# A change to a kernel

A Trainium2 kernel in raw Bass. Each change is traced through the code before it is run; then its result is given, and at the end why.

## The inputs

From the reference program:

~~~python
kernel_name = 'mk_xattn_ffn_d1_seqx_r4_7d4b97'
~~~

The reference program's inputs, by name, type and shape:

~~~text
x: float32 [4, 1024, 256]
ctx_1024: float32 [4, 77, 256]
mask_BxS2_bk0: bool [4, 77]
L0_xattn_Wq: float32 [256, 256]
L0_xattn_bq: float32 [256]
L0_xattn_Wk: float32 [256, 256]
L0_xattn_bk: float32 [256]
L0_xattn_Wv: float32 [256, 256]
L0_xattn_bv: float32 [256]
L0_xattn_Wo: float32 [256, 256]
L0_xattn_bo: float32 [256]
L0_ffn_Wr: float32 [256, 8]
L0_ffn_W1: float32 [8, 256, 1024]
L0_ffn_W2: float32 [8, 1024, 256]
~~~

## The kernel

This version passes the check below. Parts that the changes do not touch are left out, as marked.

~~~python
from contextlib import ExitStack
import numpy as np
import concourse.bass as bass
from concourse import mybir
from concourse.alu_op_type import AluOpType as ALU
F32 = mybir.dt.float32
BF16 = mybir.dt.bfloat16
I32 = mybir.dt.int32
U8 = mybir.dt.uint8
ACT = mybir.ActivationFunctionType
AX = mybir.AxisListType
P = 128
B, S, D = 4, 1024, 256
H = 16
DH = D // H
SK = 77
E, FF = 8, 1024
TOK = B * S
CAP = int(1.25 * TOK / E)
KD = D // P
HH = H // KD
TPG = 4
GT = TPG * P
NG = TOK // GT
GPB = S // GT
FC = FF // P
# ... lines 27 to 33 left out
QUARTER = 32
HALF = 64
# ... lines 36 to 43 stand in the diff
        return
    eng.wait_ge(sem, value)
def pipeline(step):
# ... lines 47 to 53 stand in the diff
    return n + 1 if n + 1 < E else None
def skipped_too(c, tiles):
    return 1 if c < tiles - 1 else SC - tiles + 1
def xattn_moe(nc, x, ctxT, mask, wqT, bq, wkT, bk, wvT, bv, woT, bo, wr, w1, w2, out):
    ctx = ExitStack()
    with ctx:
        def sb(name, shape, dt=F32):
            return ctx.enter_context(nc.sbuf_tensor(name, shape, dt))
        def sem(name):
            return ctx.enter_context(nc.semaphore(name))
        slots_dram = nc.dram_tensor("slot_rows", (E * CAP, ROW), F32, kind="Internal").ap()
        strips_dram = nc.dram_tensor("strips", (2, ROUNDS, P, GT), F32, kind="Internal").ap()
        ident = sb("ident", [P, P])
        ident16 = sb("ident16", [P, P], BF16)
        before = sb("before", [P, P], BF16)
        ones = sb("ones", [P, P], BF16)
# ... lines 70 to 77 left out
        wq_sb = sb("wq_sb", [P, KD, D])
# ... lines 79 to 81 left out
        wr_sb = sb("wr_sb", [P, KD, QUARTER])
# ... lines 83 to 96 left out
        mask_key = sb("mask_key", [SK, B])
        x_sb = sb("x_sb", [P, TOK // P, D])
        kT = sb("kT", [P, KD, B * SK])
# ... lines 100 to 106 stand in the diff
        max_nat = sb("max_nat", [P, TPG, P], BF16)
        maxT = sb("maxT", [P, GT], BF16)
        shared = sb("shared", [P, 2 * 4 * GT + ROUNDS * GT])
        attn_mem = sb("attn_mem", [P, 3, KD, GT])
# ... lines 111 to 113 left out
        averager = sb("averager", [P, P])
        bo_col = sb("bo_col", [P, KD])
        wowr_sb = sb("wowr_sb", [P, KD, QUARTER])
        lg_bias = sb("lg_bias", [P, 1])
        uT = sb("uT", [P, NG, P])
# ... lines 119 to 127 left out
        lgT = sb("lgT", [P, P])
# ... lines 129 to 150 left out
        attnU = shared[:, 2 * 4 * GT:].rearrange("p (r n) -> p r n", r=ROUNDS)
        attn_nat = xn
# ... lines 153 to 159 left out
        attnC = [attn_mem[:, i, :, :] for i in range(2)]
# ... lines 161 to 169 left out
        tps = ctx.enter_context(nc.psum_tensor("tps", [P, 4, 512], F32))
        nat = ctx.enter_context(nc.psum_tensor("nat", [P, 2, 512], F32))
        wk = [ctx.enter_context(nc.psum_tensor(f"wk{i}", [P, 512], F32)) for i in range(2)]
# ... lines 173 to 176 left out
        def nat_heads(g, k):
            return nat_banks(g, k).rearrange("p s (i n) -> p (s i) n", i=2)[:, :, 0:2 * SK].rearrange("p g (r k) -> p g r k", r=2)
        k_loaded = sem("k_loaded")
        v_loaded = sem("v_loaded")
# ... lines 181 to 186 stand in the diff
        packed = [sem(f"packed{i}") for i in range(2)]
# ... lines 188 to 200 left out
        router_zeroed = sem("router_zeroed")
# ... lines 202 to 216 left out
        rstd1_ready = sem("rstd1_ready")
# ... lines 218 to 224 stand in the diff
        rowmax_ready = sem("rowmax_ready")
# ... lines 226 to 230 left out
        probsT_ready = sem("probsT_ready")
        attn_ps = sem("attn_ps")
        attnU_ready = sem("attnU_ready")
# ... lines 234 to 236 left out
        x1_ready = sem("x1_ready")
# ... lines 238 to 247 left out
        u_ps = sem("u_ps")
        u_ready = sem("u_ready")
# ... lines 250 to 252 left out
        attn_nat_ready = sem("attn_nat_ready")
        attn_back_ps = sem("attn_back_ps")
        attn_back_ready = sem("attn_back_ready")
        lgT_ps = sem("lgT_ps")
        lgT_ready = sem("lgT_ready")
# ... lines 258 to 260 left out
        logits_ready = sem("logits_ready")
# ... lines 262 to 267 left out
        posm_ready = sem("posm_ready")
# ... lines 269 to 287 left out
        out_rows = out.rearrange("b s d -> (b s) d")
# ... lines 289 to 295 stand in the diff
        def group(g, j=0, n=TPG):
# ... lines 297 to 306 left out
        def _(sp):
            def load_x(g):
                sp.dma_start(x_sb[:, group(g), :], x_tiles[:, group(g), :]).then_inc(x_loaded[g], 16)
            sp.sem_inc(base_stored, 16)
            load_x(0)
# ... lines 312 to 325 stand in the diff
            sp.dma_start(slots_dram.rearrange("(p s) r -> p s r", p=P),
                         zeros[:, None, :].broadcast_to([P, E * CAP // P, ROW])).then_inc(slots_zeroed, 16)
            def load_weights(n):
                sp.dma_start(w1_sb[n % 2][:, :, :], w1[n].rearrange("(k p) f -> p k f", p=P)).then_inc(w_loaded[n % 2], 16)
                sp.dma_start(w2_sb[n % 2][:, :, :], w2[n].rearrange("(c p) d -> p c d", p=P)).then_inc(w_loaded[n % 2], 16)
# ... lines 331 to 352 left out
            def store_base(g):
                wait(sp, base_ready, g + 2)
                sp.dma_start(out_tiles[:, group(g), :], base[:, :, :]).then_inc(base_stored, 16)
            def load_slots(n):
# ... lines 357 to 363 stand in the diff
                    load_weights(1)
                if has(r):
                    spread(r)
                if has(o) and o > 0:
                    store_base(o - 1)
                if has(c):
                    for k in range(ROUNDS):
                        gather_sums(c, k)
                        store_strips(c, k)
                        pack_strips(c, k)
# ... lines 374 to 388 left out
        def _(pool):
# ... lines 390 to 414 left out
            def first_rstd(g):
                wait(pool, moments1, g + 1)
                wait(pool, std1_ready, g)
                inverse_std(var1, y1, yy1, rstd1, rstd1_step, mv1, 5 * g).then_inc(rstd1_ready, 1)
                wait(pool, rstd1_ready, g + 1)
                pool.tensor_tensor(std1[:, group(g)], var1[:, :], rstd1[:, :], ALU.mult).then_inc(std1_ready, 1)
            def first_norm(g):
                wait(pool, rstd1_ready, g + 1)
                wait(pool, xnT_ps, KD * g)
                for j in range(TPG):
                    last = pool.tensor_scalar(xn[:, j:j + 1, :], x_sb[:, group(g, j, 1), :], mv1[:, j, 0:1], rstd1[:, j:j + 1],
                                              ALU.subtract, ALU.mult)
                last.then_inc(xn_ready, 1)
            def add_output_bias(g):
                wait(pool, xn_ready, g + 1)
                pool.tensor_tensor(x_sb[:, group(g), :], x_sb[:, group(g), :],
                                   bo_sb[:, None, :].broadcast_to([P, TPG, D]), ALU.add).then_inc(xb_ready, 1)
# ... lines 432 to 438 left out
            def base_scales(g):
                r = rows[g % 2]
                wait(pool, base_ready, g + 1)
                pool.tensor_scalar(drop[:, :], keep[g % 2][:, :], 1.0, None, ALU.subtract).then_inc(base_step, 1)
                wait(pool, base_step, 2 * g + 1)
                pool.tensor_tensor(drs[:, :], drop[:, :], r[:, :, RSTD], ALU.mult).then_inc(base_step, 1)
                wait(pool, base_step, 2 * g + 2)
                pool.tensor_scalar(scale_b[:, :], drs[:, :], -1.0, 1.0, ALU.mult, ALU.add)
                pool.tensor_tensor(shift_b[:, :], drs[:, :], r[:, :, MEAN], ALU.mult).then_inc(scales_ready, 1)
            def rows_without_expert(g):
                wait(pool, scales_ready, g + 2)
                wait(pool, base_stored, 16 * g + 16)
                for j in range(TPG):
                    last = pool.tensor_scalar(base[:, j, :], rows[g % 2][:, j, 0:D], scale_b[:, j:j + 1], shift_b[:, j:j + 1],
                                              ALU.mult, ALU.add)
                last.then_inc(base_ready, 1)
            def dispatch(g):
                wait(pool, route_ready, g + 1)
                for j in range(TPG):
                    pool.indirect_dma_start(slots_dram, bass.IndirectOffsetOnAxis(ap=slot[g % 2][:, j:j + 1], axis=0),
                                            rows[g % 2][:, j, :], None, bounds_check=E * CAP - 1,
                                            oob_is_err=False).then_inc(rows_sent[g % 2], 16)
# ... lines 461 to 466 stand in the diff
                for b in range(first, end):
                    for m in range(KD):
# ... lines 469 to 475 stand in the diff
                    pool.affine_select(out=before[:, :], in_=before[:, :], compare_op=ALU.is_gt, fill=0.0,
# ... lines 477 to 483 left out
                    pool.memset(wowr_sb[:, :, :], 0.0)
# ... lines 485 to 519 stand in the diff
            base_scales(LAST)
            rows_without_expert(LAST)
            pool.wait_ge(base_stored, 16 * (NG + 1))
# ... lines 523 to 535 left out
        def _(act):
# ... lines 537 to 539 left out
            act.dma_start(mask_u8[:, :], mask.rearrange("(a b) k -> a (b k)", a=1).broadcast_to([P, B * SK])).then_inc(mask_loaded, 16)
            act.dma_start(wv_sb[:, :, :], wvT.rearrange("(k p) n -> p k n", p=P)).then_inc(v_loaded, 16)
# ... lines 542 to 550 stand in the diff
                act.activation(qT[g % 2][:, m, :], wk[1][:, :], ACT.Identity, bias=bq_sb[:, m:m + 1]).then_inc(q_ready, 1)
            def copy_maxT(g):
                wait(act, maxT_ps, g + 1)
                act.copy(maxT[:, :], nat[:, 0, :]).then_inc(maxT_ready, 1)
            def exponentials(g, r):
                for i in range(2):
                    wait(act, scoresT_ps, 2 * (ROUNDS * g + r) + i + 1)
                    act.activation(probsT[0:SK, r % 2, 2 * i:2 * i + 2, :], tps[0:SK, 2 * i:2 * i + 2, :], ACT.Exp,
                                   bias=mask_key[:, g // GPB:g // GPB + 1]).then_inc(probsT_ready, 1)
            def copy_attn(g, r):
# ... lines 561 to 611 stand in the diff
                    copy_maxT(n)
                    copy_attn(c, 3)
            pipeline(step)
# ... lines 615 to 622 left out
# ... lines 623 to 629 stand in the diff
            def copy_tT_slots(n):
                for k in range(KD):
                    wait(act, tT_slots_ps, 3 * n + k + 1)
                    act.copy(tT_slots[n % 2][:, k, 0:4 * P], nat[:, k, :]).then_inc(tT_slots_ready, 1)
# ... lines 634 to 658 left out
        def _(dve):
# ... lines 660 to 724 left out
            def first_norm(g):
                wait(dve, rstd1_ready, g + 1)
                wait(dve, xnT_ps, KD * g)
                for j in range(TPG):
                    last = dve.tensor_scalar(xn[:, j:j + 1, :], x_sb[:, group(g, j, 1), :], mv1[:, j, 0:1], rstd1[:, j:j + 1],
                                             ALU.subtract, ALU.mult)
                last.then_inc(xn_ready, 1)
            def row_maxima(g, k):
                j, m = k // KD, k % KD
                wait(dve, nat_ps, 2 * TPG * g + k + 1)
                if k == 0:
                    wait(dve, pieces_ready, g)
                dve.tensor_reduce(rowmax[:, j, :, m, :], nat_heads(g, k), AX.X, ALU.max).then_inc(rowmax_ready, 1)
# ... lines 738 to 753 left out
            def invert_sums(g):
                wait(dve, sums_loaded, 16 * ROUNDS * (g + 1))
                wait(dve, recip_spread, SPREADS * g)
                dve.reciprocal(rsum[:, :], sums[:, :]).then_inc(rsum_ready, 1)
            def normalise_attn(g):
                wait(dve, recip_spread, SPREADS * (g + 1))
                wait(dve, packed[g % 2], 16 * ROUNDS * (g // 2 + 1))
# ... lines 761 to 769 stand in the diff
                dve.tensor_copy(recip[:, 0, :], wk[0][:, :]).then_inc(woT_ready, 1)
            def keep_router_products():
                dve.wait_ge(wowr_ps, 1)
                dve.wait_ge(consts_set, 1)
                dve.tensor_copy(wowr_sb[:, :, 0:E], wk[0][:, 0:KD * E].rearrange("p (m e) -> p m e", m=KD)).then_inc(wowr_ready, 1)
                dve.tensor_copy(lg_bias[:, :], wk[0][:, QUARTER:QUARTER + 1]).then_inc(wowr_ready, 1)
            def normalise_strip(r):
                m, par = r // 2, r % 2
                bank = nat[:, r % 2, :].rearrange("p (t q x) -> p t q x", t=TPG, q=4)
                wait(dve, strips_ps, r + 1)
                wait(dve, attn_nat_ready, r)
                dve.reciprocal(sums_nat[:, :, :], bank[:, :, :, DH]).then_inc(sums_step, 1)
                wait(dve, sums_step, r + 1)
                dve.tensor_tensor(attn_nat[:, :, m * P + par * HALF:m * P + (par + 1) * HALF].rearrange("p t (q d) -> p t q d", q=4),
                                  bank[:, :, :, 0:DH], sums_nat[:, :, :, None].broadcast_to([P, TPG, 4, DH]), ALU.mult
# ... lines 785 to 795 stand in the diff
                    wait(dve, rows_free, g + 1)
                    wait(dve, base_ready, g)
                wait(dve, proj_ps, 2 * g + h + 1)
                dve.tensor_tensor(rows[g % 2][:, 2 * h:2 * h + 2, 0:D], projected(g, h).rearrange("p (t d) -> p t d", t=2),
                                  x_sb[:, group(g, 2 * h, 2), :], ALU.add).then_inc(x1_ready, 1)
            def second_stats(g, h):
                wait(dve, x1_ready, 2 * g + h + 1)
                for j in range(2 * h, 2 * h + 2):
                    last = dve.bn_stats(bn2[:, j, :], rows[g % 2][:, j, 0:D])
                last.then_inc(bn2_done, 1)
            def second_moments(g):
                wait(dve, bn2_done, 2 * (g + 1))
                wait(dve, rstd2_step, 8 * g)
                for j in range(TPG):
                    last = dve.bn_aggr(mv2[:, j, :], bn2[:, j, :])
                last.then_inc(moments2, 1)
# ... lines 812 to 857 left out
            def gate(g):
                r = rows[g % 2]
                wait(dve, lexp_ready, g + 1)
                dve.tensor_reduce(esum[:, :], lexp[:, :, :], AX.X, ALU.add).then_inc(gate_step, 1)
                wait(dve, gate_step, 2 * g + 1)
                dve.reciprocal(pmax[:, :], esum[:, :]).then_inc(gate_step, 1)
# ... lines 864 to 870 stand in the diff
                    find_valid_key()
# ... lines 872 to 880 stand in the diff
                    row_maxima(0, 1)
# ... lines 882 to 915 stand in the diff
                    row_maxima(n, 7)
# ... lines 917 to 926 left out
            pipeline(step)
            masked_positions(LAST - 2)
            place(LAST - 2)
            invert_sums(LAST - 1)
# ... lines 931 to 962 stand in the diff
# ... lines 963 to 1021 left out
        def _(pe):
# ... lines 1023 to 1034 left out
            def values(first):
# ... lines 1036 to 1038 left out
                for b in range(first, first + 2):
                    for k in range(KD):
                        last = pe.matmul(nat[0:SK, b // 2, (b % 2) * D:(b % 2 + 1) * D], ctx_sb[:, k, b * SK:(b + 1) * SK],
# ... lines 1042 to 1095 stand in the diff
                        last = pe.transpose(wk[0][:, at:at + P], wo_sb[:, m, k * P:(k + 1) * P], ident[:, :])
                last.then_inc(woT_ps, 1)
            def router_products():
                pe.wait_ge(woT_ready, 1)
                for m in range(KD):
                    for k in range(KD):
                        at = (m * KD + k) * P
# ... lines 1103 to 1132 left out
            def scores(g, r):
# ... lines 1134 to 1141 left out
                for q in range(4):
                    of = slice(q * QUARTER, (q + 1) * QUARTER)
                    pe.matmul(tps[0:SK, q, :], minus_piece[of, r, :], maxT[of, :], start=True, stop=False)
                for q in range(4):
                    of = slice(q * QUARTER, (q + 1) * QUARTER)
                    last = pe.matmul(tps[0:SK, q, :], kblk[of, b, m, (q % 2) * 2 + par, :], qT[g % 2][of, m, :],
# ... lines 1148 to 1185 stand in the diff
                                     start=True, stop=True)
                last.then_inc(attn_ps, 1)
            def transpose_strips(r):
# ... lines 1189 to 1194 stand in the diff
                    last = pe.transpose(nat[:, r % 2, j * P:(j + 1) * P], attnU[:, r, j * P:(j + 1) * P], ident[:, :])
                last.then_inc(strips_ps, 1)
# ... lines 1197 to 1205 stand in the diff
                    wait(pe, attn_back_ready, KD)
                if g < LAST - 1:
# ... lines 1208 to 1221 stand in the diff
                for j in range(2):
                    for m in range(KD):
                        at = (2 * h + j) * P
# ... lines 1225 to 1232 stand in the diff
                    wait(pe, attn_back_ready, KD)
# ... lines 1234 to 1243 stand in the diff
                                         attnC[g % 2][:, m, j * P:(j + 1) * P], start=(m == 0), stop=(m == KD - 1))
                last.then_inc(lgT_ps, 1)
# ... lines 1246 to 1253 stand in the diff
                wait(pe, onehot_ready, g + 1)
                wait(pe, taken_ready, g + 1)
                if g < LAST - 1:
                    wait(pe, x1_ready, 2 * g + 2)
# ... lines 1258 to 1260 left out
                for j in range(TPG):
                    pe.matmul(wk[0][:, j * E:(j + 1) * E], ones[:, :], taken[:, :], start=False, stop=False)
                for j in range(1, TPG):
                    for i in range(j):
# ... lines 1265 to 1354 stand in the diff
                wait(pe, t_slots_ready, n + 1)
# ... lines 1356 to 1363 left out
            def pair_hidden(n):
                for quarter in range(4):
                    for f in range(2):
                        at = 2 * quarter + f
# ... lines 1368 to 1437 left out
~~~

## The check

Each version is built for the chip and then run in the instruction-level simulator with its race detector on. The run must end, and the outputs must be finite and agree with the reference within bounds. A version can fail by a data race, a semaphore race, a deadlock, NaN or inf, wrong values, a read of memory that it has not written, or a refusal by the build. The simulator fills memory that was never written with NaN and refuses most reads of bytes that still belong to an earlier tile. The race detector takes semaphore waits and drains, with what follows from them, as order. Queue order serves between TensorE's matmuls and transposes, except in the row-tile case below; on another engine it does not order a compute instruction's write after an earlier compute instruction's read, whatever the distance. It also counts as data races, when nothing orders them, two engines on one PSUM bank and 32-partition quadrant, reads included; two matmuls from different row tiles of one tiling mode into one bank and quadrant; and two Pool instructions in which different Q7 cores both read or both write the same 16 partitions, the cores being counted from each operand's start partition. A wait on an engine's compute instruction covers its earlier compute instructions. Most reads of SBUF or PSUM bytes last written under another tensor's name are refused, padding included.

## Change 1, to the kernel above

~~~diff
--- before.py
+++ after.py
@@ -36,8 +36,8 @@
 ROUNDS = 4
 PIECES = 3
 WARM = 14
-KEEP_WARM = 44
-EARLY = 3
+KEEP_WARM = 24
+EARLY = 4
 LAST = NG - 1
 def wait(eng, sem, value):
     if value <= 0:
@@ -47,7 +47,7 @@
     def at(g):
         return g if 0 <= g < NG else None
     for g in range(-3, LAST):
-        step(at(g + 3), at(g + 2), at(g + 1), at(g), at(g - 1), at(g - 2))
+        step(at(g + 4), at(g + 3), at(g + 2), at(g + 1), at(g), at(g - 1), at(g - 2))
 def has(g):
     return g is not None
 def next_expert(n):
@@ -100,7 +100,7 @@
         kblk = sb("kblk", [P, B, KD, 4, SK])
         v_ones = sb("v_ones", [SK, B, H, 2 * DH])
         xn = sb("xn", [P, TPG, D])
-        xnT = sb("xnT", [P, KD, GT])
+        xnT = [sb(f"xnT{i}", [P, KD, GT]) for i in range(2)]
         qT = [sb(f"qT{i}", [P, KD, GT]) for i in range(2)]
         rowmax = sb("rowmax", [P, TPG, 4, KD, 2])
         rest1 = sb("rest1", [P, TPG, 4, KD, 2])
@@ -181,6 +181,7 @@
         mask_loaded = sem("mask_loaded")
         mask_k_loaded = sem("mask_k_loaded")
         wq_loaded = sem("wq_loaded")
+        wr_loaded = sem("wr_loaded")
         w_attn_loaded = sem("w_attn_loaded")
         x_loaded = [sem(f"x_loaded{g}") for g in range(NG)]
         strip_stored = [sem(f"strip_stored{r}") for r in range(ROUNDS)]
@@ -218,7 +219,7 @@
         xn_ready = sem("xn_ready")
         xb_ready = sem("xb_ready")
         xnT_ps = sem("xnT_ps")
-        xnT_ready = sem("xnT_ready")
+        xnT_ready = [sem(f"xnT_ready{k}") for k in range(KD)]
         q_ps = sem("q_ps")
         q_ready = sem("q_ready")
         nat_ps = sem("nat_ps")
@@ -289,7 +290,7 @@
         out_tiles = out_rows.rearrange("(t p) d -> p t d", p=P)
         wo_parts = woT.rearrange("(m g r d) n -> m r g d n", m=KD, g=4, r=2)
         WQ_LOADS = 2
-        ATTN_W_LOADS = 8
+        ATTN_W_LOADS = 7
         K_LOADS = 3
         V_LOADS = 2
         SPREADS = 16 * KD * TPG
@@ -312,14 +313,14 @@
             sp.dma_start(wq_sb[:, :, :], wqT.rearrange("(k p) n -> p k n", p=P)).then_inc(wq_loaded, 16)
             sp.dma_start(bq_sb[:, :], bq[:, :]).then_inc(wq_loaded, 16)
             load_x(1)
+            sp.wait_ge(router_zeroed, 1)
+            sp.dma_start(wr_sb[:, :, 0:E], wr.rearrange("(k p) e -> p k e", p=P)).then_inc(wr_loaded, 16)
             for m in range(KD):
                 for par in range(2):
                     sp.dma_start(wo_sb[par * HALF:(par + 1) * HALF, m, :], wo_parts[m, par]).then_inc(w_attn_loaded, 16)
             sp.dma_start(bo_sb[:, :], bo.rearrange("(a n) -> a n", a=1).broadcast_to([P, D])).then_inc(w_attn_loaded, 16)
             for k in range(KD):
                 sp.dma_start(bo_col[:, k:k + 1], bo[k * P:(k + 1) * P].rearrange("(p a) -> p a", a=1)).then_inc(w_attn_loaded, 16)
-            sp.wait_ge(router_zeroed, 1)
-            sp.dma_start(wr_sb[:, :, 0:E], wr.rearrange("(k p) e -> p k e", p=P)).then_inc(w_attn_loaded, 16)
             for g in range(2, NG):
                 load_x(g)
             sp.wait_ge(consts_set, 1)
@@ -357,7 +358,7 @@
                 wait(sp, y_ready, SC * (n - 1))
                 sp.dma_start(srow[n % 2], slots_dram[n * CAP:(n + 1) * CAP, :].rearrange("(s p) r -> p s r", p=P)
                              ).then_inc(srow_loaded[n % 2], 16)
-            def step(l, a, n, c, r, o):
+            def step(m, l, a, n, c, r, o):
                 if c == 1:
                     load_weights(0)
                 if c == 2:
@@ -461,6 +462,10 @@
             def free_rows(g):
                 wait(pool, rows_sent[g % 2], 16 * TPG * (g // 2 + 1))
                 pool.sem_inc(rows_free, 1)
+            def rows_kept(g):
+                base_scales(g)
+                rows_without_expert(g)
+                free_rows(g)
             def prepare_keys(first, end):
                 pool.wait_ge(picks_ready, 1)
                 pool.wait_ge(keys_ready, 1)
@@ -469,7 +474,7 @@
                         pool.tensor_tensor(kblk[:, b, m, :, :],
                                            kT[:, m, b * SK:(b + 1) * SK][:, None, :].broadcast_to([P, 4, SK]),
                                            headmask[:, :][:, :, None].broadcast_to([P, 4, SK]), ALU.mult).then_inc(kblk_ready, 1)
-            def step(l, a, n, c, r, o):
+            def step(m, l, a, n, c, r, o):
                 if l == 0:
                     pool.memset(ones[:, :], 1.0).then_inc(ones_set, 1)
                     pool.memset(max_nat[:, :, :], 0.0).then_inc(max_zeroed, 1)
@@ -485,35 +490,40 @@
                     pool.memset(zeros[:, :], 0.0).then_inc(consts_set, 1)
                 if has(o):
                     second_rstd(o)
-                if has(l):
-                    first_rstd(l)
+                if has(o) and o > 0:
+                    rows_kept(o - 1)
                 if l == 0:
+                    first_rstd(0)
                     prepare_keys(0, 1)
                 if l == 1:
+                    first_rstd(1)
                     prepare_keys(1, B)
                     pool.wait_ge(w_attn_loaded, 16 * ATTN_W_LOADS)
                     add_output_bias(0)
-                if has(l) and l >= EARLY:
-                    first_norm(l)
+                    add_output_bias(1)
+                if l == 2:
+                    first_rstd(2)
+                if l == 3:
+                    add_output_bias(2)
+                    first_rstd(3)
+                    add_output_bias(3)
+                if c is not None and has(m):
+                    first_rstd(m)
                 if has(o):
                     if o == 0:
                         pool.wait_ge(slots_zeroed, 16)
                     dispatch(o)
-                if has(l) and l > 0:
-                    add_output_bias(l)
-                if has(o):
-                    base_scales(o)
-                    rows_without_expert(o)
-                    free_rows(o)
+                if c is not None and has(m):
+                    first_norm(m)
+                    add_output_bias(m)
             pipeline(step)
             second_rstd(LAST - 2)
+            rows_kept(LAST - 3)
             dispatch(LAST - 2)
-            base_scales(LAST - 2)
-            rows_without_expert(LAST - 2)
-            free_rows(LAST - 2)
+            rows_kept(LAST - 2)
             second_rstd(LAST - 1)
+            dispatch(LAST - 1)
             second_rstd(LAST)
-            dispatch(LAST - 1)
             dispatch(LAST)
             base_scales(LAST - 1)
             rows_without_expert(LAST - 1)
@@ -542,9 +552,9 @@
             act.dma_start(bv_sb[:, :], bv.rearrange("(a n) -> a n", a=1).broadcast_to([P, D])).then_inc(v_loaded, 16)
             for b in range(B):
                 act.dma_start(mask_k8[:, b:b + 1], mask[b].rearrange("(k a) -> k a", a=1)).then_inc(mask_k_loaded, 16)
-            def copy_xnT(g, k):
-                wait(act, xnT_ps, KD * g + k + 1)
-                act.copy(xnT[:, k, :], wk[1 - k][:, :]).then_inc(xnT_ready, 1)
+            def copy_xnT(g):
+                wait(act, xnT_ps, KD * g + 1)
+                act.copy(xnT[g % 2][:, 0, :], wk[1][:, :]).then_inc(xnT_ready[0], 1)
             def bias_query(g, m):
                 wait(act, wq_loaded, 16 * WQ_LOADS)
                 wait(act, q_ps, KD * g + m + 1)
@@ -561,51 +571,46 @@
                 wait(act, attn_ps, ROUNDS * g + r + 1)
                 wait(act, strip_stored[r], 16 * g)
                 wait(act, sums_loaded, 16 * ROUNDS * g)
-                act.copy(attnU[:, r, :], wk[r % 2 if g < LAST else 0][:, :]).then_inc(attnU_ready, 1)
-            def copy_u(g):
-                wait(act, u_ps, g + 1)
-                act.copy(uT[:, g, :], wk[0 if g == 0 else 1][:, 0:P]).then_inc(u_ready, 1)
+                act.copy(attnU[:, r, :], wk[1 if r == 3 and g < LAST else 0][:, :]).then_inc(attnU_ready, 1)
+            def of_attn(g):
+                if g < LAST - 1:
+                    return wk[1][:, 0:P]
+                return nat[:, 0, 0:P] if g < LAST else tps[:, 2, 0:P]
             def bias_logits(g):
                 wait(act, lgT_ps, g + 1)
                 if g == 0:
                     act.wait_ge(wowr_ready, 2)
-                act.activation(lgT[:, :], wk[1][:, 0:P] if g < LAST else tps[:, 2, 0:P], ACT.Identity, bias=lg_bias[:, 0:1]).then_inc(lgT_ready, 1)
+                act.activation(lgT[:, :], of_attn(g), ACT.Identity, bias=lg_bias[:, 0:1]).then_inc(lgT_ready, 1)
             def exp_logits(g):
                 wait(act, lsc_ready, g + 1)
                 act.activation(lexp[:, :, :], lsc[:, :, :], ACT.Exp).then_inc(lexp_ready, 1)
-            def step(l, a, n, c, r, o):
+            def step(m, l, a, n, c, r, o):
                 if a == 0:
-                    copy_xnT(0, 0)
-                    copy_xnT(0, 1)
+                    copy_xnT(0)
                     bias_query(0, 0)
                 if n == 0:
                     bias_query(0, 1)
-                    copy_u(0)
-                    copy_xnT(1, 0)
-                    copy_xnT(1, 1)
+                    copy_xnT(1)
                     copy_maxT(0)
                     bias_query(1, 0)
-                    copy_u(1)
                 if has(c):
                     if c == 0:
                         act.wait_ge(mask_ready, 1)
                     exponentials(c, 0)
                     bias_query(n, 1)
                     copy_attn(c, 0)
-                    if has(a):
-                        copy_xnT(a, 0)
                     exponentials(c, 1)
-                    if has(a):
-                        copy_xnT(a, 1)
+                    if c == 0:
+                        copy_xnT(2)
                     if has(o):
                         exp_logits(o)
+                    if has(a):
+                        bias_query(a, 0)
                     copy_attn(c, 1)
                     exponentials(c, 2)
-                    if has(a):
-                        bias_query(a, 0)
+                    if has(l):
+                        copy_xnT(l)
                     copy_attn(c, 2)
-                    if has(a):
-                        copy_u(a)
                     exponentials(c, 3)
                     if has(r):
                         bias_logits(r)
@@ -623,7 +628,7 @@
             bias_logits(LAST - 1)
             copy_attn(LAST, 3)
             act.wait_ge(attn_back_ps, 2)
-            act.copy(attnC[LAST % 2][:, 1, :], nat[:, 1, :]).then_inc(attn_back_ready, 1)
+            act.copy(attnC[LAST % 2][:, 1, :], nat[:, 0, :]).then_inc(attn_back_ready, 1)
             bias_logits(LAST)
             exp_logits(LAST - 1)
             exp_logits(LAST)
@@ -761,9 +766,15 @@
                 for m in range(KD):
                     dve.tensor_tensor(attnC[g % 2][:, m, :], attnC[g % 2][:, m, :], recip[:, m, :], ALU.mult
                                       ).then_inc(attn_ready, 1)
+            def copy_xnT(g):
+                wait(dve, xnT_ps, KD * g + KD)
+                dve.tensor_copy(xnT[g % 2][:, 1, :], wk[0][:, :]).then_inc(xnT_ready[1], 1)
+            def copy_u(g):
+                wait(dve, u_ps, g + 1)
+                dve.tensor_copy(uT[:, g, :], wk[0][:, 0:P]).then_inc(u_ready, 1)
             def centre_router():
                 dve.wait_ge(averages_ps, 1)
-                dve.tensor_tensor(wr_sb[:, :, 0:E], wr_sb[:, :, 0:E], nat[:, 0, None, 2 * SK:2 * SK + E].broadcast_to([P, KD, E]),
+                dve.tensor_tensor(wr_sb[:, :, 0:E], wr_sb[:, :, 0:E], nat[:, 1, None, 0:E].broadcast_to([P, KD, E]),
                                   ALU.subtract).then_inc(wr_ready, 1)
             def keep_output_weights():
                 dve.wait_ge(woT_ps, 1)
@@ -785,11 +796,13 @@
                                   ).then_inc(attn_nat_ready, 1)
             def copy_first_back():
                 dve.wait_ge(attn_back_ps, 1)
-                dve.tensor_copy(attnC[LAST % 2][:, 0, :], nat[:, 0, :]).then_inc(attn_back_ready, 1)
+                dve.tensor_copy(attnC[LAST % 2][:, 0, :], nat[:, 1, :]).then_inc(attn_back_ready, 1)
             def projected(g, h):
                 if g < LAST - 1:
                     return wk[0][:, :]
-                return wk[1][:, :] if g < LAST else tps[:, h, :]
+                if g < LAST:
+                    return tps[:, 3, :] if h else wk[1][:, :]
+                return tps[:, h, :]
             def add_residual(g, h):
                 if h == 0:
                     wait(dve, xb_ready, g + 1)
@@ -864,7 +877,7 @@
                 dve.tensor_copy(r[:, :, TOKEN], token_no[:, group(g)])
                 wait(dve, gate_step, 2 * g + 2)
                 dve.tensor_tensor(r[:, :, GATE], pmax[:, :], keep[g % 2][:, :], ALU.mult).then_inc(route_ready, 1)
-            def step(l, a, n, c, r, o):
+            def step(m, l, a, n, c, r, o):
                 if l == 0:
                     prepare_picks()
                     first_moments(0)
@@ -872,9 +885,12 @@
                     scale_keys()
                     first_norm(0)
                     replace_masked_keys()
+                    copy_xnT(0)
+                    centre_router()
                     bias_values(0)
                 if l == 1:
                     first_moments(1)
+                    copy_u(0)
                     prepare_mask()
                 if n == 0:
                     row_maxima(0, 0)
@@ -882,34 +898,46 @@
                     first_norm(1)
                     for k in range(2, 2 * TPG):
                         row_maxima(0, k)
-                    centre_router()
                     split_maxima(0)
+                    copy_xnT(1)
                     bias_values(2)
                     first_moments(2)
                 if has(c):
                     if has(o):
                         masked_positions(o)
                         place(o)
-                    if a == 2:
+                    if c == 0:
                         first_norm(2)
+                        first_moments(3)
                     if has(r):
                         invert_sums(r)
                     row_maxima(n, 0)
+                    if c == 0:
+                        copy_u(1)
+                        copy_xnT(2)
                     if has(o):
                         scale_logits(o)
-                    if has(l):
-                        first_moments(l)
                     row_maxima(n, 1)
+                    if c == 0:
+                        first_norm(3)
+                    if has(m):
+                        first_moments(m)
                     row_maxima(n, 2)
                     if has(o):
                         gate(o)
+                    if c == 0:
+                        copy_u(2)
+                    if has(l):
+                        copy_xnT(l)
                     row_maxima(n, 3)
-                    row_maxima(n, 4)
                     if has(r):
                         normalise_attn(r)
-                    else:
+                    row_maxima(n, 4)
+                    row_maxima(n, 5)
+                    if has(l):
+                        copy_u(l)
+                    if not has(r):
                         keep_output_weights()
-                    row_maxima(n, 5)
                     row_maxima(n, 6)
                     if has(r):
                         add_residual(r, 0)
@@ -931,32 +959,32 @@
             scale_logits(LAST - 2)
             gate(LAST - 2)
             normalise_strip(0)
+            normalise_attn(LAST - 1)
             normalise_strip(1)
             copy_first_back()
-            normalise_attn(LAST - 1)
             add_residual(LAST - 1, 0)
             normalise_strip(2)
             take_logits(LAST - 1)
             normalise_strip(3)
+            second_stats(LAST - 1, 0)
+            add_residual(LAST - 1, 1)
+            second_stats(LAST - 1, 1)
+            second_moments(LAST - 1)
             choose(LAST - 1)
-            add_residual(LAST - 1, 1)
             masked_positions(LAST - 1)
             place(LAST - 1)
-            second_stats(LAST - 1, 0)
-            second_stats(LAST - 1, 1)
-            second_moments(LAST - 1)
             add_residual(LAST, 0)
             second_stats(LAST, 0)
             scale_logits(LAST - 1)
             take_logits(LAST)
+            gate(LAST - 1)
             add_residual(LAST, 1)
             second_stats(LAST, 1)
-            gate(LAST - 1)
             second_moments(LAST)
             choose(LAST)
             masked_positions(LAST)
+            place(LAST)
             scale_logits(LAST)
-            place(LAST)
             gate(LAST)
             def normalise_slots(n):
                 r = srow[n % 2]
@@ -1042,54 +1070,61 @@
                                          wv_sb[:, k, :], start=(k == 0), stop=(k == KD - 1))
                     if b % 2:
                         last.then_inc(v_ps, 1)
-            def transpose_xn(g, k, n, c):
+            def transpose_xn(g, k, a, c):
                 wait(pe, xn_ready, g + 1)
                 if g == 0:
                     wait(pe, kT_ready, KD)
                 elif k == 0:
-                    wait(pe, q_ready, KD * n + KD)
-                elif has(c):
-                    wait(pe, attnU_ready, ROUNDS * c + 1)
+                    wait(pe, q_ready, KD * (g - 1) + (1 if has(c) else KD))
+                    if g == 2:
+                        wait(pe, q_ready, KD * 1 + KD)
+                elif g == 1:
+                    wait(pe, u_ready, 1)
+                elif c == 0:
+                    wait(pe, u_ready, g)
                 else:
-                    wait(pe, u_ready, 1)
+                    wait(pe, attnU_ready, ROUNDS * c + 2)
                 for j in range(TPG):
                     last = pe.transpose(wk[1 - k][:, j * P:(j + 1) * P], xn[:, j, k * P:(k + 1) * P], ident[:, :])
                 last.then_inc(xnT_ps, 1)
             def query(g, m, c):
                 if m == 0:
                     wait(pe, wq_loaded, 16 * WQ_LOADS)
-                    wait(pe, xnT_ready, KD * (g + 1))
+                    for k in range(KD):
+                        wait(pe, xnT_ready[k], g + 1)
                     if has(c):
-                        wait(pe, attnU_ready, ROUNDS * c + 2)
+                        wait(pe, q_ready, KD * (g - 1) + KD)
                 else:
                     wait(pe, q_ready, KD * g + 1)
                     if has(c):
                         wait(pe, attnU_ready, ROUNDS * c)
-                    if g == 1:
-                        wait(pe, u_ready, 2)
                 for k in range(KD):
-                    last = pe.matmul(wk[1][:, :], wq_sb[:, k, m * P:(m + 1) * P], xnT[:, k, :],
+                    last = pe.matmul(wk[1][:, :], wq_sb[:, k, m * P:(m + 1) * P], xnT[g % 2][:, k, :],
                                      start=(k == 0), stop=(k == KD - 1))
                 last.then_inc(q_ps, 1)
             def centre_router():
-                pe.wait_ge(w_attn_loaded, 16 * ATTN_W_LOADS)
+                pe.wait_ge(wr_loaded, 16)
                 pe.wait_ge(averager_set, 1)
                 for k in range(KD):
-                    last = pe.matmul(nat[:, 0, 2 * SK:2 * SK + E], averager[:, :], wr_sb[:, k, 0:E], start=(k == 0), stop=(k == KD - 1))
+                    last = pe.matmul(nat[:, 1, 0:E], averager[:, :], wr_sb[:, k, 0:E], start=(k == 0), stop=(k == KD - 1))
                 last.then_inc(averages_ps, 1)
-            def router_of_x(g):
-                bank = wk[0 if g == 0 else 1]
+            def router_of_x(g, c):
+                for k in range(KD):
+                    wait(pe, xnT_ready[k], g + 1)
                 if g == 0:
                     pe.wait_ge(wr_ready, 1)
+                elif g == 1:
+                    wait(pe, attnU_ready, 1)
                 else:
-                    wait(pe, q_ready, KD * g + 1)
+                    wait(pe, attnU_ready, ROUNDS * c + (2 if g == 2 else 3))
                 for k in range(KD):
                     for j in range(TPG):
-                        last = pe.matmul(bank[j * QUARTER:(j + 1) * QUARTER, 0:P], wr_sb[:, k, :], xnT[:, k, j * P:(j + 1) * P],
-                                         start=(k == 0), stop=(k == KD - 1))
+                        last = pe.matmul(wk[0][j * QUARTER:(j + 1) * QUARTER, 0:P], wr_sb[:, k, :],
+                                         xnT[g % 2][:, k, j * P:(j + 1) * P], start=(k == 0), stop=(k == KD - 1))
                 last.then_inc(u_ps, 1)
             def transpose_output_weights(c):
-                wait(pe, attnU_ready, ROUNDS * c + 3)
+                pe.wait_ge(w_attn_loaded, 16 * ATTN_W_LOADS)
+                wait(pe, u_ready, 4)
                 for m in range(KD):
                     for k in range(KD):
                         at = (m * KD + k) * P
@@ -1148,38 +1183,32 @@
                                      start=False, stop=True)
                     if q % 2:
                         last.then_inc(scoresT_ps, 1)
-            def weigh_values(g, r, a, n, rr, o):
+            def weigh_values(g, r, l, n, rr, o):
                 m, par = r // 2, r % 2
                 if r == 0:
                     wait(pe, v_ready, B if g // GPB > 1 else B // 2)
-                if g == LAST:
-                    if r == 0:
-                        wait(pe, posm_ready, LAST - 1)
-                    else:
-                        wait(pe, attnU_ready, ROUNDS * g + r)
-                elif r == 0:
-                    if has(o):
-                        wait(pe, posm_ready, o + 1)
-                    elif has(rr):
+                if r == 0:
+                    if g > 1:
+                        wait(pe, posm_ready, g - 1)
+                    elif g == 1:
                         wait(pe, wowr_ready, 2)
                     else:
-                        wait(pe, xnT_ready, KD * a)
-                elif r == 1:
-                    if has(a):
-                        wait(pe, xnT_ready, KD * a + 1)
+                        wait(pe, xnT_ready[1], 2)
+                elif g == LAST or r == 1:
+                    wait(pe, attnU_ready, ROUNDS * g + r)
+                    if g == 0:
+                        wait(pe, xnT_ready[1], 3)
+                elif r == 2:
+                    if has(l):
+                        wait(pe, xnT_ready[1], l + 1)
                     else:
-                        wait(pe, q_ready, KD * n + KD)
-                elif r == 2:
-                    if has(a):
-                        wait(pe, xnT_ready, KD * a + KD)
-                    else:
-                        wait(pe, attnU_ready, ROUNDS * g + 1)
+                        wait(pe, attnU_ready, ROUNDS * g + 2)
                 elif has(rr):
                     wait(pe, logits_ready, rr + 1)
                 else:
-                    wait(pe, u_ready, a + 1)
+                    wait(pe, xnT_ready[0], l + 1)
                 wait(pe, probsT_ready, 2 * (ROUNDS * g + r) + 2)
-                bank = wk[r % 2 if g < LAST else 0]
+                bank = wk[1 if r == 3 and g < LAST else 0]
                 for q in range(4):
                     h = m * HH + 2 * q + par
                     last = pe.matmul(bank[q * QUARTER:(q + 1) * QUARTER, :], v_ones[:, g // GPB, h, :], probsT[0:SK, r % 2, q, :],
@@ -1189,6 +1218,8 @@
                 if r == 0:
                     wait(pe, maxT_ready, NG)
                 elif r == 2:
+                    wait(pe, lgT_ready, LAST)
+                elif r == 3:
                     wait(pe, attn_back_ready, 1)
                 wait(pe, attnU_ready, ROUNDS * LAST + r + 1)
                 for j in range(TPG):
@@ -1197,9 +1228,12 @@
             def transpose_back(m):
                 wait(pe, attn_nat_ready, 2 * m + 2)
                 for j in range(TPG):
-                    last = pe.transpose(nat[:, m, j * P:(j + 1) * P], attn_nat[:, j, m * P:(m + 1) * P], ident[:, :])
+                    last = pe.transpose(nat[:, 1 - m, j * P:(j + 1) * P], attn_nat[:, j, m * P:(m + 1) * P], ident[:, :])
                 last.then_inc(attn_back_ps, 1)
-            def project(g, h, c):
+            def keep_warm(n):
+                for _ in range(n):
+                    pe.matmul(wk[1][:, :], ones[:, :], max_nat[:, :, :].rearrange("p t c -> p (t c)"), start=True, stop=True)
+            def project(g, h, c, l):
                 if g < LAST:
                     wait(pe, attn_ready, KD * (g + 1))
                 else:
@@ -1208,14 +1242,14 @@
                     bank = wk[0][:, :]
                     if h == 0:
                         wait(pe, attnU_ready, ROUNDS * c + 3)
+                        if has(l):
+                            wait(pe, u_ready, l + 1)
                     else:
                         wait(pe, x1_ready, 2 * g + 1)
                 elif g < LAST:
-                    bank = wk[1][:, :]
-                    if h == 0:
-                        wait(pe, lgT_ready, g + 1)
-                    else:
-                        wait(pe, logits_ready, g + 1)
+                    bank = tps[:, 3, :] if h else wk[1][:, :]
+                    if h:
+                        wait(pe, probsT_ready, 2 * ROUNDS * NG)
                 else:
                     bank = tps[:, h, :]
                     wait(pe, probsT_ready, 2 * ROUNDS * NG)
@@ -1225,8 +1259,11 @@
                         last = pe.matmul(bank[:, j * D:(j + 1) * D], attnC[g % 2][:, m, at:at + P],
                                          wo_sb[:, m, :], start=(m == 0), stop=(m == KD - 1))
                 last.then_inc(proj_ps, 1)
-            def router_of_attn(g, a, c):
-                bank = wk[1][:, :] if g < LAST else tps[:, 2, :]
+            def router_of_attn(g, l, c):
+                if g < LAST - 1:
+                    bank = wk[1][:, :]
+                else:
+                    bank = nat[:, 0, :] if g < LAST else tps[:, 2, :]
                 if g == 0:
                     pe.wait_ge(wowr_ready, 1)
                 if g == LAST:
@@ -1234,10 +1271,12 @@
                     wait(pe, probsT_ready, 2 * ROUNDS * NG)
                 else:
                     wait(pe, attn_ready, KD * (g + 1))
-                    if has(a):
-                        wait(pe, u_ready, a + 1)
+                    if g == LAST - 1:
+                        wait(pe, attn_nat_ready, 1)
+                    elif has(l):
+                        wait(pe, xnT_ready[0], l + 1)
                     else:
-                        wait(pe, attnU_ready, ROUNDS * c + (2 if c < LAST else 0))
+                        wait(pe, q_ready, KD * NG)
                 for m in range(KD):
                     for j in range(TPG):
                         last = pe.matmul(bank[j * QUARTER:(j + 1) * QUARTER, 0:P], wowr_sb[:, m, :],
@@ -1246,8 +1285,6 @@
             def transpose_logits(g):
                 bank = wk[1][:, :] if g < LAST else tps[:, 2, :]
                 wait(pe, lgT_ready, g + 1)
-                if g == LAST - 1:
-                    wait(pe, x1_ready, 2 * g + 1)
                 pe.transpose(bank[:, 0:P], uT[:, g, :], ident[:, :])
                 pe.transpose(bank[:, P:2 * P], lgT[:, :], ident[:, :]).then_inc(logits_ps, 1)
             def count_before(g):
@@ -1265,90 +1302,100 @@
                         last = pe.matmul(wk[0][:, j * E:(j + 1) * E], ones[:, :], onehot[:, i, :], start=False,
                                          stop=(j == TPG - 1 and i == j - 1))
                 last.then_inc(prefix_ps, 1)
-            def step(l, a, n, c, r, o):
+            def step(m, l, a, n, c, r, o):
                 if a == 0:
                     warm()
                     keys()
                     pe.wait_ge(ident_ready, 1)
-                    transpose_xn(0, 0, n, c)
-                    transpose_xn(0, 1, n, c)
+                    transpose_xn(0, 0, a, c)
+                    transpose_xn(0, 1, a, c)
+                    centre_router()
                     values(0)
                     query(0, 0, c)
+                    router_of_x(0, c)
                 if n == 0:
                     query(0, 1, c)
                     for k in range(2 * TPG):
                         natural_scores(0, k)
                     values(2)
-                    centre_router()
-                    router_of_x(0)
-                    transpose_xn(1, 0, n, c)
-                    transpose_xn(1, 1, n, c)
+                    transpose_xn(1, 0, a, c)
+                    transpose_xn(1, 1, a, c)
                     transpose_maxima(0)
                     query(1, 0, c)
-                    router_of_x(1)
                 if has(c):
                     scores(c, 0)
+                    if has(o):
+                        count_before(o)
                     query(n, 1, c)
                     natural_scores(n, 0)
-                    weigh_values(c, 0, a, n, r, o)
-                    if has(a):
-                        transpose_xn(a, 0, n, c)
+                    weigh_values(c, 0, l, n, r, o)
                     scores(c, 1)
+                    if c == 0:
+                        router_of_x(1, c)
+                        transpose_xn(2, 0, a, c)
+                        transpose_xn(2, 1, a, c)
                     natural_scores(n, 1)
                     if has(a):
-                        transpose_xn(a, 1, n, c)
+                        query(a, 0, c)
+                    weigh_values(c, 1, l, n, r, o)
+                    scores(c, 2)
                     natural_scores(n, 2)
-                    weigh_values(c, 1, a, n, r, o)
-                    scores(c, 2)
+                    if c == 0:
+                        router_of_x(2, c)
+                    if has(l):
+                        transpose_xn(l, 0, a, c)
+                        transpose_xn(l, 1, a, c)
                     natural_scores(n, 3)
-                    if has(a):
-                        query(a, 0, c)
+                    weigh_values(c, 2, l, n, r, o)
                     natural_scores(n, 4)
-                    weigh_values(c, 2, a, n, r, o)
-                    if has(a):
-                        router_of_x(a)
                     scores(c, 3)
                     natural_scores(n, 5)
+                    if has(l):
+                        router_of_x(l, c)
                     if has(r):
-                        router_of_attn(r, a, c)
+                        router_of_attn(r, l, c)
                     else:
                         transpose_output_weights(c)
                     natural_scores(n, 6)
                     if has(r):
-                        project(r, 0, c)
+                        project(r, 0, c, l)
                     natural_scores(n, 7)
                     if has(r):
                         transpose_logits(r)
-                        project(r, 1, c)
+                        project(r, 1, c, l)
                     else:
                         router_products()
                     transpose_maxima(n)
-                    weigh_values(c, 3, a, n, r, o)
-                    if has(r):
-                        count_before(r)
+                    weigh_values(c, 3, l, n, r, o)
             pipeline(step)
             scores(LAST, 0)
+            count_before(LAST - 2)
+            pe.wait_ge(attnU_ready, ROUNDS * LAST)
+            keep_warm(8)
             scores(LAST, 1)
             weigh_values(LAST, 0, None, None, LAST - 1, LAST - 2)
+            keep_warm(4)
             scores(LAST, 2)
             weigh_values(LAST, 1, None, None, LAST - 1, LAST - 2)
             transpose_strips(0)
+            keep_warm(3)
             scores(LAST, 3)
+            transpose_strips(1)
             weigh_values(LAST, 2, None, None, LAST - 1, LAST - 2)
-            transpose_strips(1)
+            router_of_attn(LAST - 1, None, LAST)
+            project(LAST - 1, 0, LAST, None)
             transpose_back(0)
-            router_of_attn(LAST - 1, None, LAST)
-            project(LAST - 1, 0, LAST)
             weigh_values(LAST, 3, None, None, LAST - 1, LAST - 2)
             transpose_strips(2)
+            pe.wait_ge(x1_ready, 2 * (LAST - 1) + 1)
             transpose_logits(LAST - 1)
-            project(LAST - 1, 1, LAST)
             transpose_strips(3)
+            project(LAST - 1, 1, LAST, None)
             transpose_back(1)
             count_before(LAST - 1)
-            project(LAST, 0, None)
+            project(LAST, 0, None, None)
             router_of_attn(LAST, None, None)
-            project(LAST, 1, None)
+            project(LAST, 1, None, None)
             transpose_logits(LAST)
             count_before(LAST)
             def transpose_slots(n):
~~~

### Trace

1. Hunks, in order.
- KEEP_WARM 24, EARLY 4; `pipeline` gains a leading argument `m` = g+4.
- `xnT` becomes two SBUF tensors; new `wr_loaded`; `xnT_ready` becomes one semaphore per k.
- SP: the `wr` load moves earlier and onto `wr_loaded`; ATTN_W_LOADS 8 to 7.
- Pool: `rows_kept(o - 1)`, and new places for `first_rstd`, `first_norm`, `add_output_bias`.
- ACT: `copy_xnT` covers k=0 only, `copy_u` leaves, `of_attn` picks a bank, `attnU` is copied from wk[0] except strip 3 of the groups before LAST.
- DVE: takes `copy_xnT` (k=1, wk[0]) and `copy_u` (wk[0]); router averages sit in nat bank 1; tail reordered.
- PE: `transpose_xn`, `query`, `router_of_x`, `weigh_values`, `project`, `router_of_attn` get new waits and banks; `count_before(o)` moves to the next step; the tail is reordered with `keep_warm`.

2. Trip table. TOK = 4096, GT = 512, so NG = 8, LAST = 7 and KD = 2. `for g in range(-3, LAST)` gives c = g up to 6.
- g=-2: m=2, l=1, a=0. g=-1: m=3, l=2, a=1, n=0.
- c=0: m=4, l=3, a=2, n=1. c=2: m=6, l=5, a=4, n=3, r=1, o=0.
- c=4: m None, l=7, a=6, n=5, r=3, o=2.
- c=5: l None (at(8)), a=7, n=6, r=4, o=3.
- c=6: a None, n=7, r=5, o=4.

3. SP counts. w_attn_loaded increments: 4 for wo parts, 1 for bo, 2 for bo_col, which is 7 = ATTN_W_LOADS. wr has its own semaphore, waited at 16 by PE `centre_router`; DVE subtracts after `averages_ps`, which covers that. Closed.

4. Start-up. Can PE hang at `router_of_x(0)` on `wr_ready`? DVE at l==0 runs `copy_xnT(0)` and then `centre_router`, whose `averages_ps` PE gives before `values(0)`. DVE then reaches `copy_u(0)` at l==1, waiting for `u_ps` 1, which PE gives at a==0. Averages use nat bank 1 and values(0) use bank 0 (`b // 2`). Closed by those orders.

5. wk[0] at c=0. `transpose_xn(1,1)` waits u_ready 1; strip 0 waits `xnT_ready[1]` 2; `router_of_x(1)` waits attnU_ready 1; `transpose_xn(2,1)` waits u_ready 2; strip 1 waits `xnT_ready[1]` 3; `router_of_x(2)` waits attnU_ready 2; `transpose_xn(3,1)` waits u_ready 3; strip 2 waits `xnT_ready[1]` 4; `router_of_x(3)` waits attnU_ready 3; `transpose_output_weights` waits u_ready 4. Each names the reader of the previous content. Closed.

6. wk[0] at c=2. `count_before(0)` waits `x1_ready` 2, the read of projection (0,1), the last use of that bank. Strip 0 waits posm_ready g-1 = 1, which is o+1. `transpose_xn(5,1)` waits attnU_ready 4*2+2 = 10, strip 2 waits `xnT_ready[1]` 6, `router_of_x(5)` waits attnU_ready 11, `project(1,0)` waits u_ready 6. Closed.

7. Do the two xnT slots get overwritten early? `copy_xnT(l)` writes slot l%2, last read by `query(l-2, 1)` and `router_of_x(l-2)`, both ahead of `transpose_xn(l, ...)` on PE. The copies wait on `xnT_ps` from the later transpose, and a wait on an engine's compute instruction covers its earlier compute instructions. For qT, `bias_query(a, 0)` writes qT[c%2] part 0, while `scores(c, 0)` and `scores(c, 1)` read part 0; both precede `query(a, 0, c)` on PE, and strips 2 and 3 use part 1. Closed.

8. Pool. In step c, `first_rstd(m)` needs moments1 from `first_moments(m)`, which DVE issues before `gate(o)`; `dispatch(o)` follows. `first_norm(m)` waits xnT_ps 2m; for m=4 that is 8, reached by `transpose_xn(3,1)` in the same step. `rows_kept(o - 1)` serves rows of r-2 ahead of `add_residual(r, 0)`. The initial count of `rows_free` is left out, but this is the group whose slot r needs. No cycle appears here.

9. wk[1], steps c=1 to 4. `transpose_xn(l,0)` waits q_ready 2(l-1)+1, the bias read of query(a,0). `router_of_attn(r, l, c)` then waits `xnT_ready[0]` l+1, the ACT copy of that transpose. At c=4, l=7 the wait is for 8, and ACT has issued copy_xnT 0 to 7 by then. Closed for these trips.

10. wk[1] at c=5. Here l is None and r=4, so `router_of_attn(4, None, 5)` goes past `if g == LAST - 1` (4 is not 6) and past `elif has(l)`, to `wait(pe, q_ready, KD * NG)`, which is q_ready >= 16. Is 16 reached by then?
The only increments are in `bias_query`, one per call, each after `wait(act, q_ps, KD * g + m + 1)`. ACT's calls before has(c) are (0,0), (0,1), (1,0): 3. Each step c adds `bias_query(n, 1)` and, while a exists, `bias_query(a, 0)`. Steps 0 to 5 add 12, the last two being (6,1) = 14 and (7,0) = 15. The total is 15.

11. Can the sixteenth come from elsewhere? It is `bias_query(7, 1)`, with n=7, in step c=6. It waits q_ps 16, given by `query(7, 1, 6)`. PE's step body is printed whole: at c=5 it issues `query(n, 1, c)` with n=6 and `query(a, 0, c)` with a=7, then `router_of_attn`. `query(7, 1)` stands in the next trip, behind the blocked wait on PE's own stream. PE waits for ACT, and ACT's increment needs a later PE instruction. No schedule breaks this.

12. Does c=6 share it? There r=5 and `query(7, 1, 6)` comes before `router_of_attn(5, None, 6)`, so 16 is reachable. The fault belongs to c=5 alone, where wk[1]'s last reader is bias_query(7,0), at count 15.

13. Tail, briefly. `router_of_attn(LAST - 1)` uses nat bank 0 after `attn_nat_ready` 1; `transpose_strips(2)` waits lgT_ready 7, the read of that bank; projection (6,1) uses tps bank 3 after probsT_ready 64. These look ordered, but are never reached.

14. Weighing. The bank handovers before c=5 close at their waits, and no earlier certain fault was found. The q_ready >= 16 wait at c=5 can see at most 15 and sits ahead of the instruction that would lead to the sixteenth. The forecast is that PE stops there, the other engines then stop behind it, and the run never ends.

Verdict before the run: it deadlocks (chance of passing: 3 in 100).

### Result

The version deadlocked.

~~~text
DeadlockException: Deadlock detected!
simulate(): machine quiescent with 52 timeline(s) still parked — deadlock:
  core 0 I-1349: parked on SemWait { wait: SyncWait { sync_type: semaphore, id: 194, ant_name: Some("lgT_ps"), wait_mode: sem_ge_imm, wait_value: Some(5), wait_reg: None }, receive_overhead_ns: 8 }
  core 0 I-2644: parked on SemWait { wait: SyncWait { sync_type: semaphore, id: 162, ant_name: Some("nat_ps"), wait_mode: sem_ge_imm, wait_value: Some(55), wait_reg: None }, receive_overhead_ns: 7 }
  core 0 I-269: parked on SemWait { wait: SyncWait { sync_type: semaphore, id: 171, ant_name: Some("attnU_ready"), wait_mode: sem_ge_imm, wait_value: Some(24), wait_reg: None }, receive_overhead_ns: 0 }
  core 0 I-4783: parked on SemWait { wait: SyncWait { sync_type: semaphore, id: 161, ant_name: Some("q_ready"), wait_mode: sem_ge_imm, wait_value: Some(16), wait_reg: None }, receive_overhead_ns: 29 }
[cut]
~~~

## Trying a fix

Steps 10 to 12 found this fault. I-4783 is parked on `q_ready` at 16, the new `KD * NG` wait. `lgT_ps` at 5 is the product it blocks. The repair asks for 15 at c=5 and 16 at c=6. The message is cut.

~~~diff
--- before.py
+++ after.py
@@ -1277,5 +1277,5 @@
                         wait(pe, xnT_ready[0], l + 1)
                     else:
-                        wait(pe, q_ready, KD * NG)
+                        wait(pe, q_ready, KD * NG - (LAST - 1 - c))
                 for m in range(KD):
                     for j in range(TPG):
~~~

The wait becomes 15 at c=5, the read of query(7,0), and 16 at c=6, the read of query(7,1), so wk[1] stays guarded and both counts are reachable. Group LAST - 1 takes the earlier branch. The risk lies in the tail, never reached before: its nat, wk[1] and tps handovers look closed on the printed waits, but some ACT and DVE lines there are left out. Chance of passing: 85 in 100.

The patched version passed the check.

The run confirms that with 15 at c=5 and 16 at c=6 the kernel ends with right outputs, and that the tail, which the failing run never reached, holds; the patched version was not run on a chip. The patch cures the fault: each value names the last bias read of wk[1] before the product. It adds no further order and gives up no part of the change. The printed code shows no second place to mend.

## Why change 1 failed

The rule comes from the code: a wait must be reachable from increments that do not depend on later instructions of the waiting queue. The kernel before the change had no `q_ready` wait in `router_of_attn`: at c=5 `a` was 7, so it waited on `u_ready` for `a + 1`, and its fallback, used at c=6, waited on `attnU_ready`.

A chip would hang too: the debugging page of the Trainium skill names an unsatisfiable set of semaphore waits as a cause of hangs. Not run on one.

The trace in hindsight. The forecast of a deadlock was right, and by the real cause. Steps 10 and 11 decided it. The wait parked at 16 and the patched run, which gets past the wait for 15, together bear out their count. Step 12 also holds: the patched version still waits for 16 at c=6, and its run ends. Step 8 left the initial count of `rows_free` open because its lines are left out; the patched version keeps that code unaltered and passes, which settles it for the check. The same goes for the tail in step 13, never reached in the failing run. No second fault was named, and none showed.

To carry over. When a software-pipelined kernel gains a lookahead stage, evaluate each fallback wait in every draining trip, where the stage's index is None. Compare its value with the increments reachable before later instructions of the waiting engine, since a final total such as `KD * NG` may be due only one trip later.
